# A change to a kernel

A Trainium2 kernel in raw Bass. Each change is traced through the code before it is run; then its result is given, and at the end why.

## The inputs

The reference program's inputs, by name, type and shape:

~~~text
x: float32 [8, 256, 256]
ctx_1024: float32 [8, 256, 256]
g_xattn: float32 [2]
g_ffn: float32 [2]
L0_xattn_ln_l_w: float32 [256]
L0_xattn_ln_l_b: float32 [256]
L0_xattn_ln_c_w: float32 [256]
L0_xattn_ln_c_b: float32 [256]
L0_xattn_Wq: float32 [256, 1024]
L0_xattn_Wkv: float32 [256, 2048]
L0_xattn_Wo: float32 [1024, 256]
L0_xattn_bo: float32 [256]
L0_ffn_wg: float32 [32, 256]
L0_ffn_w1: float32 [32, 256, 256]
L0_ffn_w2: float32 [32, 256, 256]
L0_ffn_w3: float32 [32, 256, 256]
L0_ffn_sw1: float32 [256, 256]
L0_ffn_sw2: float32 [256, 256]
L0_ffn_sw3: float32 [256, 256]
L1_xattn_Wq: float32 [256, 256]
L1_xattn_bq: float32 [256]
L1_xattn_Wk: float32 [256, 256]
L1_xattn_bk: float32 [256]
L1_xattn_Wv: float32 [256, 256]
L1_xattn_bv: float32 [256]
L1_xattn_Wo: float32 [256, 256]
L1_xattn_bo: float32 [256]
L1_xattn_rel: float32 [16, 65]
L1_ffn_weight: float32 [256, 256]
~~~

## The kernel

This version passes the check below. Parts that the changes do not touch are left out, as marked.

~~~python
from contextlib import ExitStack
import numpy as np
import concourse.bass as bass
from concourse import mybir
P = 128
ALU = mybir.AluOpType
ACT = mybir.ActivationFunctionType
F32 = mybir.dt.float32
F32R = mybir.dt.float32r
U32 = mybir.dt.uint32
AX = mybir.AxisListType
EPS = 1e-5
# ... lines 13 to 23 left out
):
    B, S, D = x.shape
    INNER = Wq.shape[1]
    H0, D0 = 16, INNER // 16
    PAIRS = H0 // 2
    E, F = wg.shape[0], w1.shape[2]
# ... lines 30 to 32 left out
    T = S // P
    C = D // P
    CAP = int(1.25 * N * K / E)
    H1 = rel.shape[0]
    DK = D // H1
    WIDTH = rel.shape[1] - 1
# ... lines 39 to 41 left out
    scratch_rel = nc.dram_tensor("scratch_rel", [H1, P, 4 * P - 1], F32, kind="Internal").ap()
    scratch_xe = nc.dram_tensor("scratch_xe", [E * CAP, D], F32, kind="Internal").ap()
    scratch_oe = nc.dram_tensor("scratch_oe", [E * CAP, D], F32, kind="Internal").ap()
    with stack as keep:
        def alloc(where):
            def sb(name, shape, dt=F32):
                return where.enter_context(nc.sbuf_tensor(name, shape, dt))
            return sb
        sb = alloc(keep)
        ident = sb("ident", [P, P])
# ... lines 52 to 76 left out
    def sb(n, shape, dt=F32):
        return phase.enter_context(nc.sbuf_tensor(f"{name}_{n}", shape, dt))
    def ps(n, shape, dt=F32):
        return phase.enter_context(nc.psum_tensor(f"{name}_{n}", shape, dt))
    def sem(n):
        return keep.enter_context(nc.semaphore(f"{name}_{n}"))
# ... lines 83 to 99 left out
        self.engine, self.sem, self.per_round = engine, sem, per_round
# ... lines 101 to 108 left out
class Router:
    def __init__(self, nc, keep, env):
        E, K, G, LG, T, C, D, S = (env[k] for k in ("E", "K", "G", "LG", "T", "C", "D", "S"))
        self.nc, self.env = nc, env
        own_sb, _, sem = make_tools(nc, keep, keep, "r")
        carve = env["carve"]
        def sb(name, shape, dt=F32):
            return carve(shape, dt)
# ... lines 117 to 119 left out
        self.before = sb("before", [P, P])
# ... lines 121 to 172 left out
        self.tables_ready = sem("tables_ready")
        self.wgT_ready = sem("wgT_ready")
        self.E, self.K, self.G, self.LG, self.T, self.C, self.S = E, K, G, LG, T, C, S
# ... lines 176 to 191 left out
        nc, T = self.nc, self.T
# ... lines 193 to 199 left out
    def normalise(self, b, p):
        nc, T = self.nc, self.T
        self.dve.wait_ge(self.rstd_ready, b + 1)
        for t in range(T):
            nc.vector.tensor_scalar(self.xf[p][:, t, :], self.rows(b, t),
                                    self.moments[:, t, 0:1], self.rstd[:, t:t + 1], ALU.subtract, ALU.mult).then_inc(self.xf_ready, 1)
    def shift(self, b, logits, freed=None):
        nc, T, E = self.nc, self.T, self.E
# ... lines 208 to 211 left out
        nc.vector.tensor_tensor(self.logits[:], raw, self.neg_max[:].unsqueeze(2).to_broadcast([P, T, E]), ALU.add).then_inc(self.shifted_ready, 1)
# ... lines 213 to 216 left out
        nc, T, E, G, LG = self.nc, self.T, self.E, self.G, self.LG
# ... lines 218 to 235 left out
        nc, T, E, K, G = self.nc, self.T, self.E, self.K, self.G
# ... lines 237 to 257 left out
    def index(self, b, p, places, freed=None):
        nc, T, E, K, CAP = self.nc, self.T, self.E, self.K, self.CAP
# ... lines 260 to 274 left out
        self.own.done(nc.vector.tensor_tensor(self.weight[:], self.etop[:, :, 0:K], self.rwsum[:].unsqueeze(2).to_broadcast([P, T, K]), ALU.mult))
        self.step(nc.vector.tensor_scalar(self.away[:], self.fits[:], -FAR, FAR, ALU.mult, ALU.add))
        nc.vector.tensor_tensor(self.send_index[p][:], self.kept[:], self.away[:], ALU.add).then_inc(self.index_ready, 1)
# ... lines 278 to 280 left out
    def tables(self, pool):
        nc = self.nc
        nc.gpsimd.iota(self.count_e[:], [[1, self.E]], base=0, channel_multiplier=0,
                       allow_small_or_imprecise_dtypes=True).then_inc(self.tables_ready, 1)
        nc.gpsimd.memset(self.ones[:], 1.0).then_inc(self.tables_ready, 1)
        nc.gpsimd.memset(self.earlier[:, 0, :], 0.0).then_inc(self.tables_ready, 1)
        pool.wait_ge(self.tables_ready, 3)
        nc.gpsimd.affine_select(out=self.before[:], in_=self.ones[:], compare_op=ALU.is_gt, fill=0.0, base=0,
                                pattern=[[1, P]], channel_multiplier=-1).then_inc(self.tables_ready, 1)
    def rstds(self, pool, b, p):
        nc, T, eps, neg_half = self.nc, self.T, self.env["eps"], self.env["neg_half"]
        pool.wait_ge(self.moments_ready, T * (b + 1))
        nc.gpsimd.tensor_tensor(self.var_eps[:], self.moments[:, :, 1], eps[:, 0:T], ALU.add).then_inc(self.own_pool, 1)
# ... lines 294 to 308 left out
    def take_turned(self, act, b, bank):
        act.wait_ge(self.turned, b + 1)
        self.nc.scalar.copy(self.env["xfT_all"][:, :, self.S * b:self.S * (b + 1)], bank.rearrange("p (c s) -> p c s", c=self.C)).then_inc(self.xfT_ready, 1)
# ... lines 312 to 314 left out
    def turn(self, pe, b, p, bank):
        pe.wait_ge(self.xf_ready, self.T * (b + 1))
        for c in range(self.C):
            for t in range(self.T):
                ins = self.nc.tensor.transpose(bank[:, c * self.S + t * P:c * self.S + (t + 1) * P],
                                               self.xf[p][:, t, c * P:(c + 1) * P], self.env["ident"][:])
# ... lines 321 to 329 left out
    def count_places(self, pe, b, places):
        pe.wait_ge(self.chosen_ready, b + 1)
        pe.wait_ge(self.places_used, b)
        T = self.T
        self.nc.tensor.matmul(places, self.before[:], self.chosen[:].rearrange("p t e -> p (t e)"), start=True, stop=False)
        self.nc.tensor.matmul(places, self.ones[:], self.earlier[:, 0:T, :].rearrange("p t e -> p (t e)"), start=False, stop=True).then_inc(self.places_ready, 1)
def xattn0(nc, keep, env):
# ... lines 337 to 339 left out
    ident, gates, tgates, neg_half = env["ident"], env["gates"], env["tgates"], env["neg_half"]
    eps, x_all = env["eps"], env["x_all"]
    scratch_rel, scratch_xe = env["scratch_rel"], env["scratch_xe"]
    B, D, INNER, T, C, PAIRS, D0, H0 = (env[k] for k in ("B", "D", "INNER", "T", "C", "PAIRS", "D0", "H0"))
    H1, WIDTH, E, CAP, router, wg = (env[k] for k in ("H1", "WIDTH", "E", "CAP", "router", "wg"))
    sw1, sw2, sw3, s1, s2, s3, shared_loaded = (env[k] for k in ("sw1", "sw2", "sw3", "s1", "s2", "s3", "shared_loaded"))
    S = T * P
# ... lines 347 to 353 stand in the diff
        ps_scores = ps("scores", [P, 2, 2, T, S])
        ps_pv = ps("pv", [P, 512])
        ps_sums = ps("sums", [P, 512])
        ps_work = ps("work", [P, 2, 512])
        w2 = [[sb(f"w{n}_{part}", [P, C, INNER], F32R) for part in ("hi", "lo")] for n in ("q", "k", "v")]
        wo = sb("wo", [P, PAIRS, D])
# ... lines 360 to 369 left out
        turned2 = {n: [sb(f"{n}T_{part}", [P, C, S], F32R) for part in ("hi", "lo")] for n in ("ctx", "lat")}
        qT0, kT0 = sb("qT0", [P, PAIRS, S]), sb("kT0", [P, PAIRS, S])
        v0 = sb("v0", [P, T, H0, D0])
        probs = sb("probs", [P, 2, 2, T, S])
        qT1, kT1 = sb("qT1", [P, PAIRS, S]), sb("kT1", [P, PAIRS, S])
        v1 = sb("v1", [P, T, H0, D0])
# ... lines 376 to 385 stand in the diff
        zeros = sb("zeros", [P, ZR * D])
        qkT = {"q": (qT0, qT1), "k": (kT0, kT1)}
# ... lines 388 to 398 stand in the diff
        w_hi = sem("w_hi")
        w_lo = sem("w_lo")
        wo_loaded = sem("wo_loaded")
        params_loaded = sem("params_loaded")
        inputs_loaded = [sem(f"inputs_loaded{i}") for i in range(2)]
        rel_stored = sem("rel_stored")
        zeroed = sem("zeroed")
        consts_ready = sem("consts_ready")
        tables_ready = sem("tables_ready")
# ... lines 408 to 416 left out
        ready = {n: sem(f"{n}_in_bank") for n in ("ctx", "lat", "projection", "late")}
        bank_free = [sem(f"bank_free{i}") for i in range(2)]
        turned_out = sem("turned_out")
        front_hi = sem("front_hi")
        front_lo = sem("front_lo")
        scores_ready = sem("scores_ready")
        exp_ready = sem("exp_ready")
# ... lines 424 to 441 stand in the diff
        for i, use in enumerate([(n, 0) for n in FIRST] + [u for b in range(B) for j in range(PAIRS) for u in uses_at(b, j)] + [(n, LAST) for n in LATE]):
            where[use] = (i % 2, i // 2)
        nth = {}
        for b in range(B):
            projections = FIRST[2:] if b == 0 else [n for n, of, _ in USES if of == 1][2:]
            for names in (projections, LATE):
                for i, n in enumerate(names):
                    nth[n, b] = len(names) * b + i + 1
        def wait_emptied(eng, name, b):
            k, nth_of_bank = where[name, b]
            eng.wait_ge(bank_free[k], nth_of_bank + 1)
        block = phase.enter_context(nc.Block())
        @block.sync
        def _(sp):
# ... lines 456 to 474 left out
            sp.dma_start(scratch_rel, relpad.unsqueeze(1).to_broadcast([H1, P, 4 * P - 1])).then_inc(rel_stored, 16)
            for b in range(B):
# ... lines 477 to 480 left out
                if b == 0:
                    sp.wait_ge(rel_stored, 16)
# ... lines 483 to 488 left out
        def _(pool):
            nc.gpsimd.memset(ident[:], 0.0).then_inc(consts_ready, 1)
# ... lines 491 to 494 left out
            nc.gpsimd.affine_select(out=ident[:], in_=ident[:], compare_op=ALU.not_equal, fill=1.0, base=0,
# ... lines 496 to 498 left out
            def rstds(b, part):
# ... lines 500 to 502 left out
                own.done(nc.gpsimd.tensor_tensor(var_eps[:, lo:hi], moments[:, lo:hi, 1], eps[:, lo:hi], ALU.add))
# ... lines 504 to 511 left out
            for b in range(B):
                for j in range(PAIRS):
# ... lines 514 to 517 left out
                    if 2 <= b < LAST and j >= 6:
                        send(b - 2, 2 * (j - 6))
                        send(b - 2, 2 * (j - 6) + 1)
                    if b >= 1 and j == (4 if b == LAST else 5):
                        router.rstds(pool, b - 1, (b - 1) % 2)
                    if b == LAST and j == 4:
# ... lines 524 to 527 left out
            for n in range(4, 8):
                send(LAST - 2, n)
            for n in range(8):
                send(LAST - 1, n)
        @block.vector
        def _(dve):
            own = Ordered(dve, dve_steps, 4 * T)
            def front(b, step):
# ... lines 536 to 544 left out
                elif step == 1:
                    dve.wait_ge(rstd_ready, 2 * b + 1)
                    dve.wait_ge(ready["lat"], b)
                    for t in range(T):
                        own.done(nc.vector.tensor_scalar(xn[:, t, :], x_all[:, T * b + t, :], moments[:, t, 0:1], rstd[:, t:t + 1],
                                                         ALU.subtract, ALU.mult))
                elif step == 2:
# ... lines 552 to 555 left out
                    dve.wait_ge(ready["ctx"], b)
                    for t in range(T):
                        nc.vector.tensor_scalar(cn[:, t, :], cin[p][:, t, :], moments[:, T + t, 0:1], rstd[:, T + t:T + t + 1],
                                                ALU.subtract, ALU.mult).then_inc(cn_ready, 1)
                    for t in range(T):
                        nc.vector.bn_aggr(moments[:, 2 * T + t, :], stats[:, 2 * T + t, :]).then_inc(moments_ready, 1)
                else:
                    dve.wait_ge(rstd_ready, 2 * b + 2)
                    for t in range(T):
                        m = 2 * T + t
                        nc.vector.tensor_scalar(xn[:, t, :], xn[:, t, :], moments[:, m, 0:1], rstd[:, m:m + 1],
                                                ALU.subtract, ALU.mult).then_inc(xn_ready, 1)
            def clip(g):
                dve.wait_ge(exp_ready, g + 1)
                nc.vector.tensor_scalar(probs[:, g % 2], probs[:, g % 2], float(np.exp(CLIP)), float(np.exp(-CLIP)),
                                        ALU.min, ALU.max).then_inc(clip_ready, 1)
            def take(name, b):
                k, _ = where[name, b]
                bank = ps_work[:, k, :]
                if name in ("ctx", "lat"):
# ... lines 576 to 591 stand in the diff
                    t = int(name[1])
                    dve.wait_ge(ready["late"], nth[name, b])
                    dve.wait_ge(xb_ready, b + 1)
                    nc.vector.scalar_tensor_tensor(x_all[:, T * b + t, :], bank[:, 0:D], tgates[:, 0:1], x_all[:, T * b + t, :],
                                                   ALU.mult, ALU.add).then_inc(bank_free[k], 1)
                    if t == T - 1:
                        wait_emptied(dve, "y0", b)
                        wait_emptied(dve, "y1", b)
                        dve.sem_inc(x_updated, 1)
                elif name == "places":
# ... lines 602 to 618 stand in the diff
                            router.experts(b - 2)
                    for name, of in uses_at(b, j):
                        if (name, of) not in early:
                            take(name, of)
                    if j == 2 and b >= 1:
                        with_bias(b - 1)
# ... lines 625 to 630 left out
                    if j == (4 if last else 6) and b >= 1:
                        router.normalise(b - 1, (b - 1) % 2)
                    if j >= 5 and b + 2 < B:
                        front(b + 2, j - 4)
                    if j == 6 and last:
                        router.groups(b - 1)
# ... lines 637 to 648 stand in the diff
            for step in range(4):
                front(0, step)
            take("ctx", 0)
            take("lat", 0)
            nc.vector.memset(relpad, 0.0).then_inc(relpad_steps, 1)
            dve.wait_ge(relpad_steps, 1)
            lead = P + P // 2 - 1
            nc.vector.tensor_scalar(relpad[:, lead:lead + WIDTH + 1], rel_in[:], -1.0, None, ALU.mult).then_inc(relpad_steps, 1)
            for n in range(3):
                dve.wait_ge(w_hi, n + 1)
                nc.vector.tensor_tensor(w2[n][1][:], w_rows[n], w2[n][0][:].bitcast(F32), ALU.subtract).then_inc(w_lo, 1)
            for step in range(4):
                front(1, step)
            clip(0)
# ... lines 663 to 668 stand in the diff
            router.moments_of(LAST)
        @block.scalar
        def _(act):
            def take(name, b):
                k, _ = where[name, b]
                bank = ps_work[:, k, :]
                if name in ("ctx", "lat"):
                    n = ("ctx", "lat").index(name)
                    act.wait_ge(ready[name], b + 1)
# ... lines 678 to 682 left out
                    act.sem_inc(bank_free[k], 1)
                    nc.scalar.copy(turned2[name][0][:], turned[:]).then_inc(front_hi, 1)
                elif name[0] in "qk":
                    act.wait_ge(ready["projection"], nth[name, b])
                    m = 2 * int(name[1])
                    nc.scalar.copy(qkT[name[0]][b % 2][:, m:m + 2, :].rearrange("p m s -> p (m s)"), bank).then_inc(bank_free[k], 1)
                elif name[0] == "v":
                    act.wait_ge(ready["projection"], nth[name, b])
                    t, half = divmod(int(name[1]), 2)
                    hs = H0 // 2
                    nc.scalar.copy(v_heads[b % 2][:, t, half * hs:(half + 1) * hs, :], bank.rearrange("p (h d) -> p h d", d=D0)).then_inc(bank_free[k], 1)
                elif name == "xf":
                    router.take_turned(act, b, bank)
                    act.wait_ge(router.xfT_ready, b + 1)
                    act.sem_inc(bank_free[k], 1)
# ... lines 698 to 712 stand in the diff
                        take("ctx", b + 1)
                    if j + 2 < PAIRS or b < LAST:
                        exp(PAIRS * b + j + 2)
                    outputs(b, j)
                    for name, of in uses_at(b, j):
                        if name != "ctx":
# ... lines 719 to 724 left out
            nc.scalar.copy(router.wgT, ps_work[:, 1, 0:C * E].rearrange("p (c e) -> p c e", c=C)).then_inc(router.wgT_ready, 1)
            take("ctx", 0)
            take("lat", 0)
            for n in range(3):
                act.wait_ge(w_loaded[n], 16)
                nc.scalar.copy(w2[n][0][:], w_rows[n]).then_inc(w_hi, 1)
# ... lines 731 to 737 left out
        def _(pe):
# ... lines 739 to 742 left out
            def use(name, b):
                k, nth_of_bank = where[name, b]
                pe.wait_ge(bank_free[k], nth_of_bank)
                bank = ps_work[:, k, :]
                if name in ("ctx", "lat"):
                    rows = {"ctx": cn, "lat": xn}[name]
                    pe.wait_ge({"ctx": cn_ready, "lat": xn_ready}[name], T * (b + 1))
                    for c in range(C):
                        for t in range(T):
                            ins = nc.tensor.transpose(bank[:, c * S + t * P:c * S + (t + 1) * P], rows[:, t, c * P:(c + 1) * P], ident[:])
                    ins.then_inc(ready[name], 1)
                elif name[0] in "qk" and name[1:]:
                    src, w = {"q": ("lat", w2[0]), "k": ("ctx", w2[1])}[name[0]]
                    pe.wait_ge(front_lo, 2 * b + ("ctx", "lat").index(src) + 1)
# ... lines 757 to 763 left out
                    ins.then_inc(ready["projection"], 1)
                elif name[0] == "v":
                    pe.wait_ge(front_lo, 2 * b + 1)
                    if b == 0:
                        pe.wait_ge(w_lo, 3)
                    t, half = divmod(int(name[1]), 2)
                    for c in range(C):
# ... lines 771 to 781 stand in the diff
                            ins = nc.tensor.matmul(bank[:, i * S:(i + 1) * S], pick[:, 2 * j:2 * j + 2, :].rearrange("p h d -> p (h d)"), rinv2[part],
                                                   start=(part == 0), stop=(part == 1))
                    ins.then_inc(ready["late"], 1)
                elif name[0] == "y":
                    t = int(name[1])
                    if t == 0:
                        wait_emptied(pe, "r2", b)
                        wait_emptied(pe, "r3", b)
                    if b == 0:
                        pe.wait_ge(wo_loaded, 16)
                    for m in range(PAIRS):
                        o = oT_late[:, m - OWN, :] if m >= OWN else oT_own[b % 2][:, m, :]
                        ins = nc.tensor.matmul(bank[:, 0:D], o[:, t * P:(t + 1) * P], wo[:, m, :], start=(m == 0), stop=(m == PAIRS - 1))
                    ins.then_inc(ready["late"], 1)
                elif name == "xf":
                    router.turn(pe, b, b % 2, bank)
                elif name == "logits":
# ... lines 799 to 801 left out
            def scores(b, j):
                g = PAIRS * b + j
# ... lines 804 to 808 left out
                for h in range(2):
                    rows = slice(h * D0, (h + 1) * D0)
# ... lines 811 to 814 left out
            def values(b, j):
                g = PAIRS * b + j
                pe.wait_ge(clip_ready, g + 1)
                pe.wait_ge(o_out, OUTS * b + j)
                if j == 0:
                    for n in range(4):
# ... lines 821 to 834 stand in the diff
                        scores(b, j + 2)
                    elif b < LAST:
                        scores(b + 1, j + 2 - PAIRS)
                    if j == 0 and b < LAST:
                        use("ctx", b + 1)
                    values(b, j)
# ... lines 841 to 846 stand in the diff
                ins = nc.tensor.transpose(ps_work[:, 1, c * E:(c + 1) * E], wg_rows[:, c * P:(c + 1) * P], ident[0:E, 0:E])
            ins.then_inc(wg_turned, 1)
            pe.wait_ge(router.wgT_ready, 1)
            for name in FIRST:
                use(name, 0)
            pe.wait_ge(router.tables_ready, 4)
            pe.wait_ge(tables_ready, 4)
# ... lines 854 to 857 left out
            for name in LATE:
                use(name, LAST)
def moe(nc, keep, env):
    w1, w2, w3, s1, s2, s3, router, xfT = (env[k] for k in ("w1", "w2", "w3", "s1", "s2", "s3", "router", "xfT_all"))
    shared_loaded = env["shared_loaded"]
    x_all, ident, tgates = (env[k] for k in ("x_all", "ident", "tgates"))
    scratch_xe, scratch_oe = env["scratch_xe"], env["scratch_oe"]
    E, CAP, NT, D, F, C = (env[k] for k in ("E", "CAP", "NT", "D", "F", "C"))
    Wq1, bq1, Wk1, bk1, Wv1, bv1, Wo1, bo1, sign_w = (env[k] for k in ("Wq1", "bq1", "Wk1", "bk1", "Wv1", "bv1", "Wo1", "bo1", "sign_w"))
    l1_parts, swT, sel, b_cols, b_neg, bv_row, bo1_g = (env[k] for k in ("l1_parts", "swT", "sel", "b_cols", "b_neg", "bv_row", "bo1_g"))
    DK, SCALE1, H1, rel_bias, scratch_rel = (env[k] for k in ("DK", "SCALE1", "H1", "rel_bias", "scratch_rel"))
# ... lines 869 to 872 left out
    LAST = env["B"] - 1
    assert (LAST % 2, NG) == (1, 4)
    tails = ((0, 2, P), (2, 3, CAP - 2 * P))
    with ExitStack() as phase:
        sb, ps, sem = make_tools(nc, phase, keep, "m")
# ... lines 878 to 880 left out
        T = NT // env["B"]
        turned_rows = ps_turn[:, 0, :]
        logits, places = ps_turn[:, 1, 0:T * E], ps_turn[:, 0, 0:T * E]
# ... lines 884 to 949 left out
        def _(sp):
# ... lines 951 to 968 left out
            sp.dma_start(rel_bias[:], bass.AP(scratch_rel.tensor, P - 1, [[4 * P - 2, P], [P * (4 * P - 1), H1], [1, 3 * P]])).then_inc(bias_loaded, 16)
            sp.wait_ge(bias_loaded, 16)
            for p in range(2):
                router.wait_sent(sp, LAST - 1 + p, p)
# ... lines 973 to 990 left out
        def _(pool):
            router.rstds(pool, LAST, 1)
            router.send(pool, LAST, 1)
            for p in range(2):
                router.wait_sent(pool, LAST - 1 + p, p)
            def low_w3(e, p):
                pool.wait_ge(w13_hi, 2 * (e + 1))
                nc.gpsimd.tensor_tensor(w13_2[p][1][1][:], w3s[p][:], w13_2[p][1][0][:].bitcast(F32), ALU.subtract).then_inc(w3_lo, 1)
            def split_w2(e, p):
# ... lines 1000 to 1004 left out
                nc.gpsimd.tensor_tensor(w2_2[p][1][:], w2s[p][:], w2_2[p][0][:].bitcast(F32), ALU.subtract).then_inc(w2_lo, 1)
# ... lines 1006 to 1022 left out
        def _(dve):
            router.on_vector(dve)
            def layer1_selectors():
# ... lines 1026 to 1030 left out
                for (n, part), at in blocks.items():
                    for k in at:
                        nc.vector.tensor_copy(sel[n][part][:, :, :, k, :], ident[:].rearrange("p (m h i) -> p m h i", m=4, h=2)).then_inc(sel_ready, 1)
            def layer1_weights():
# ... lines 1035 to 1041 left out
                nc.vector.tensor_tensor(sw_sign, sw_pos, sw_neg, ALU.subtract).then_inc(sign_ready, 1)
                for n in l1_parts:
                    nc.vector.tensor_copy(l1_parts[n][0][:], l1_rows[n][:]).then_inc(hi_ready, 1)
                for i, n in enumerate(l1_parts):
                    dve.wait_ge(hi_ready, i + 1)
                    nc.vector.tensor_tensor(l1_parts[n][1][:], l1_rows[n][:], l1_parts[n][0][:].bitcast(F32), ALU.subtract).then_inc(lo_ready, 1)
            def low_w1(e, p):
                dve.wait_ge(w13_hi, 2 * e + 1)
                nc.vector.tensor_tensor(w13_2[p][0][1][:], w1s[p][:], w13_2[p][0][0][:].bitcast(F32), ALU.subtract).then_inc(w1_lo, 1)
            def add_shared(g):
                for half in range(2):
                    dve.wait_ge(z_ready, 2 * g + half + 1)
                    t = g * TG + 2 * half
                    at = x_all[:, t:t + 2, :].rearrange("p t d -> p (t d)")
                    nc.vector.scalar_tensor_tensor(out=at, in0=ps_out[:, half, :], scalar=tgates[:, 2:3], in1=at,
                                                   op0=ALU.mult, op1=ALU.add).then_inc(z_out, 1)
            def shared_a(g):
# ... lines 1059 to 1061 left out
                for m in range(FC):
                    nc.vector.scalar_tensor_tensor(out=act_a[:, m, :], in0=act_t[:, m, :], scalar=1.0, in1=ps_h[:, 0, m, :],
                                                   op0=ALU.add, op1=ALU.mult).then_inc(sh_a, 1)
# ... lines 1065 to 1091 left out
            def gate(e):
                dve.wait_ge(tanh_ready, e + 1)
                dve.wait_ge(gated_lo, e)
                for m in range(FC):
                    nc.vector.scalar_tensor_tensor(out=e_a[:, m, :], in0=e_tanh[:, m, :], scalar=1.0, in1=ps_h[:, 0, m, 0:CAP],
                                                   op0=ALU.add, op1=ALU.mult).then_inc(a_ready, 1)
# ... lines 1098 to 1102 left out
            def low_inputs(e, p):
                dve.wait_ge(xeT_hi, e + 1)
                nc.vector.tensor_tensor(xeT2[p][1][:], ps_turn[:, :, 0:CAP], xeT2[p][0][:].bitcast(F32), ALU.subtract).then_inc(xeT_lo, 1)
            def low_gated(e, p):
                dve.wait_ge(gated_hi, e + 1)
                nc.vector.tensor_tensor(gated2[p][1][:], e_gated[:], gated2[p][0][:].bitcast(F32), ALU.subtract).then_inc(gated_lo, 1)
# ... lines 1109 to 1118 left out
        def _(act):
# ... lines 1120 to 1123 left out
            def high_weights(e, p):
                act.wait_ge(w13_loaded[p], 16 * (e - p) + 32)
                for n, w in enumerate((w1s, w3s)):
                    nc.scalar.copy(w13_2[p][n][0][:], w[p][:]).then_inc(w13_hi, 1)
# ... lines 1128 to 1135 left out
            nc.scalar.copy(swT[:].rearrange("p c s -> p (c s)"), turned_rows).then_inc(swT_ready, 1)
            shared(3)
            def take_inputs(e, p):
                act.wait_ge(e_turned, e + 1)
                nc.scalar.copy(xeT2[p][0][:], ps_turn[:, :, 0:CAP]).then_inc(xeT_hi, 1)
            def high_gated(e, p):
                act.wait_ge(gated_ready, FC * (e + 1))
                nc.scalar.copy(gated2[p][0][:], e_gated[:]).then_inc(gated_hi, 1)
# ... lines 1144 to 1146 left out
            def put_outputs(e, p):
                for n, (lo, hi, rows) in enumerate(tails):
# ... lines 1149 to 1151 left out
                    nc.scalar.copy(oe[p][0:rows, lo:hi, :], ps_out[0:rows, n, 0:(hi - lo) * D].rearrange("p (c d) -> p c d", d=D)).then_inc(oe_ready, 1)
# ... lines 1153 to 1171 left out
        def _(pe):
# ... lines 1173 to 1197 left out
            pe.wait_ge(router.xfT_ready, LAST + 1)
# ... lines 1199 to 1204 left out
            pe.wait_ge(router.places_used, LAST + 1)
# ... lines 1206 to 1249 left out
            pe.wait_ge(router.index_ready, LAST + 1)
# ... lines 1251 to 1266 left out
def xattn1(nc, keep, env):
    ctx_in, out = env["ctx_in"], env["out"]
    w2, swT, sel, b_cols, b_neg, bv_row, bo_g = (env[k] for k in ("l1_parts", "swT", "sel", "b_cols", "b_neg", "bv_row", "bo1_g"))
    x_all, ident, neg_half, eps, tgates, rel_bias = (env[k] for k in ("x_all", "ident", "neg_half", "eps", "tgates", "rel_bias"))
    row_index, row_weight, scratch_oe = env["row_index"], env["row_weight"], env["scratch_oe"]
    B, T, C, D, K, DK = (env[k] for k in ("B", "T", "C", "D", "K", "DK"))
    H = env["H1"]
    S = T * P
    GR = P // 32
    M = H // 2
    STRIP = P // GR
    SLOTS = 2 * GR
    BY_DVE = (1, 4, 7, 10, 13)
    WORK = 3
    with ExitStack() as phase:
        sb, ps, sem = make_tools(nc, phase, keep, "c")
# ... lines 1283 to 1307 left out
        probs = carve([P, 2, T, S])
        rinv = sb("rinv", [P, T, H])
        pT = sb("pT", [P, SLOTS, T, S])
        o_parts = sb("o_parts", [P, H // GR, S])
        USES = (("ctx", True, 0), ("oj0", False, 2), ("oj1", False, 2), ("k", True, 2), ("o", False, 4), ("x", True, 4), ("y", False, 6),
# ... lines 1313 to 1322 left out
        ready = {u[0]: sem(f"{u[0]}_in_bank") for u in USES if len(u[0]) != 2 or u[0][0] not in "qk"}
        stack_in_bank = sem("stack_in_bank")
        STACKS = [u[0] for u in USES if u[0] not in ready]
        hi_out = {n: sem(f"{n}_hi_out") for n in ("ctx", "k", "o", "x3", "x", "q")}
        bank_free = [sem(f"bank_free{i}") for i in range(WORK)]
# ... lines 1328 to 1371 left out
        def _(sp):
# ... lines 1373 to 1378 left out
            sp.wait_ge(ready["ctx"], 1)
            load(1)
            with sp.Fori(1, B // 2) as i:
                for p in range(2):
                    b = 2 * i + p
                    sp.wait_ge(ready["ctx"], b)
# ... lines 1385 to 1391 left out
        def _(pool):
            oc = Ordered(pool, own_combine, 2)
            def gather(b):
                pool.wait_ge(gathered, 16 * T * K * b)
                pool.wait_ge(summed, b)
# ... lines 1397 to 1404 left out
            def combine(b, p):
# ... lines 1406 to 1415 left out
                nc.gpsimd.tensor_tensor(x2[p][:], rows[:, :, 0, :], rows[:, :, 1, :], ALU.add).then_inc(summed, 1)
            def rstds(b, late):
                mine = (own_front_rstd, own_late_rstd)[late]
                pool.wait_ge((f_moments, l_moments)[late], T * (b + 1))
                nc.gpsimd.tensor_tensor(var_eps[:, late, :], moments[:, late, :, 1], eps[:, 0:T], ALU.add).then_inc(mine, 1)
                pool.wait_ge(mine, b + 1)
                nc.gpsimd.tensor_tensor(rstd[:, late, :], var_eps[:, late, :], neg_half[:, 0:T], ALU.pow).then_inc((f_rstd, l_rstd)[late], 1)
            def with_bias(b, p):
                pool.wait_ge(x2_ready, T * (b + 1))
                nc.gpsimd.tensor_tensor(xb[p][:], x2[p][:], bo_g[:].unsqueeze(1).to_broadcast([P, T, D]), ALU.add).then_inc(xb_ready, 1)
# ... lines 1426 to 1454 left out
        def _(dve):
            of = Ordered(dve, own_front, T)
            ol = Ordered(dve, own_late, T)
            def front(b, p, step=None):
                if step in (None, 0):
                    dve.wait_ge(summed, b + 1)
                    of.start(b)
                    for t in range(T):
                        nc.vector.scalar_tensor_tensor(out=x2[p][:, t, :], in0=x2[p][:, t, :], scalar=tgates[:, 2:3],
                                                       in1=x_all[:, bass.ds(T * b + t, 1), :].rearrange("p t d -> p (t d)"),
                                                       op0=ALU.mult, op1=ALU.add).then_inc(x2_ready, 1)
# ... lines 1466 to 1474 left out
                if step in (None, 3):
                    dve.wait_ge(f_rstd, b + 1)
                    dve.wait_ge(ready["x"], b)
                    for t in range(T):
                        nc.vector.tensor_scalar(xn[:, t, :], x2[p][:, t, :], moments[:, 0, t, 0:1], rstd[:, 0, t:t + 1],
                                                ALU.subtract, ALU.mult).then_inc(xn_ready, 1)
            def late(b, p, step=None):
# ... lines 1482 to 1491 left out
                if step in (None, 2):
                    dve.wait_ge(l_rstd, b + 1)
                    dve.wait_ge(ready["x3"], b)
                    for t in range(T):
                        nc.vector.tensor_scalar(x3n[:, t, :], x3[p][:, t, :], moments[:, 1, t, 0:1], rstd[:, 1, t:t + 1],
                                                ALU.subtract, ALU.mult).then_inc(x3n_ready, 1)
            def take(name, b, p):
                if name not in STACKS:
                    bank = ps_work[:, BANK[name], :]
                    free = bank_free[BANK[name]]
                    if name in ("ctx", "x3", "x", "o"):
                        dve.wait_ge(hi_out[name], b + 1)
                        hi, lo = turned2[name]
                        nc.vector.tensor_tensor(lo[:].rearrange("p c s -> p (c s)"), bank, hi[:].bitcast(F32).rearrange("p c s -> p (c s)"),
                                                ALU.subtract).then_inc(free, 1)
# ... lines 1507 to 1514 left out
                    elif name == "v":
                        dve.wait_ge(ready["v"], b + 1)
                        dve.wait_ge(pv_ready, groups(b - 2, H - 1))
                        nc.vector.tensor_tensor(v_cols[p][:, :, :, 0:DK], bank.rearrange("p (t h d) -> p t h d", t=T, d=DK),
                                                bv_row[:].rearrange("p (h d) -> p h d", d=DK).unsqueeze(1).to_broadcast([P, T, H, DK]),
                                                ALU.add).then_inc(v_ready, 1)
                        dve.wait_ge(v_ready, b + 1)
                        dve.sem_inc(free, 1)
                    elif name in ("oj0", "oj1"):
                        t = int(name[2])
                        joined = bank[:, 0:H * (DK + 1)].rearrange("p (h d) -> p h d", d=DK + 1)
                        dve.wait_ge(ready[name], b + 1)
                        nc.vector.reciprocal(rinv[:, t, :], joined[:, :, DK]).then_inc(rinv_ready, 1)
                        dve.wait_ge(rinv_ready, T * b + t + 1)
                        dve.wait_ge(ready["o"], b)
                        nc.vector.tensor_tensor(o_rows[:, t, :].rearrange("p (h d) -> p h d", d=DK), joined[:, :, 0:DK],
                                                rinv[:, t, :].unsqueeze(2).to_broadcast([P, H, DK]), ALU.mult).then_inc(free, 1)
                    elif name == "y":
                        dve.wait_ge(ready["y"], b + 1)
# ... lines 1534 to 1541 left out
                    else:
                        dve.wait_ge(ready["ff"], b + 1)
                        for t in range(T):
                            nc.vector.scalar_tensor_tensor(out=x3[p][:, t, :], in0=bank[:, t * D:(t + 1) * D], scalar=tgates[:, 3:4],
                                                           in1=x3[p][:, t, :], op0=ALU.mult, op1=ALU.add).then_inc(fin_ready, 1)
# ... lines 1547 to 1644 left out
        def _(pe):
# ... lines 1646 to 1726 left out
            def scores(b, p, h):
                m, at = h // 2, slice(64 * (h % 2), 64 * (h % 2) + 64)
# ... lines 1729 to 1812 left out
~~~

## The check

Each version is built for the chip and then run in the instruction-level simulator with its race detector on. The run must end, and the outputs must be finite and agree with the reference within bounds. A version can fail by a data race, a semaphore race, a deadlock, NaN or inf, wrong values, a read of memory that it has not written, or a refusal by the build. The simulator fills memory that was never written with NaN and refuses most reads of bytes that still belong to an earlier tile.

## Change 1, to the kernel above

~~~diff
--- before.py
+++ after.py
@@ -347,7 +347,7 @@
     SC = D0 ** -0.5
     STRIP = P // 4
     OWN = 6
-    OUTS = PAIRS + 1
+    OUTS = PAIRS
     LAST = B - 1
     with ExitStack() as phase:
         sb, ps, sem = make_tools(nc, phase, keep, "a")
@@ -376,10 +376,10 @@
         oT_own = [sb(f"oT{i}", [P, OWN, S]) for i in range(2)]
         oT_late = sb("oT_late", [P, PAIRS - OWN, S])
         prep = sb("prep", [P, 4, S])
-        ones_at = sb("ones_at", [P, 2 * STRIP - 1])
-        fold = sb("fold", [P, PAIRS, 2])
-        pick = sb("pick", [H0, H0, D0], F32R)
-        rinv_parts = sb("rinv_parts", [H0, 2, S], F32R)
+        TWOS = PAIRS // 2
+        ones_at = sb("ones_at", [P, 2 * TWOS - 1 + STRIP - TWOS])
+        pick = sb("pick", [P, H0, D0], F32R)
+        rinv_parts = sb("rinv_parts", [P, 2, S], F32R)
         rel_in = sb("rel_in", [H1, WIDTH + 1])
         ZR = 2
         ZERO_DMAS = E * CAP // (P * ZR)
@@ -388,11 +388,10 @@
         v_heads = (v0, v1)
         w_rows = [a.rearrange("p (c n) -> p c n", c=C) for a in
                   (qT1[:].rearrange("p m s -> p (m s)"), probs[:].rearrange("p a b t s -> p (a b t s)"), v1[:].rearrange("p t h d -> p (t h d)"))]
-        relpad = prep[0:H1, 0:2, :].rearrange("p m s -> p (m s)")[:, 0:4 * P - 1]
+        relpad = oT_own[1][0:H1, 0:2, :].rearrange("p m s -> p (m s)")[:, 0:4 * P - 1]
         bo_row = prep[:, 2, :]
         wg_rows = prep[0:E, 3, :]
-        sums = prep[:, 0, :]
-        rinv = prep[0:H0, 2, :]
+        both_tiles = prep[:].rearrange("p (k h) s -> p k h s", h=2)
         rinv2 = [rinv_parts[:, part, :] for part in range(2)]
         wg_turned = sem("wg_turned")
         w_loaded = [sem(f"w{n}_loaded") for n in "qkv"]
@@ -424,18 +423,20 @@
         clip_ready = sem("clip_ready")
         pv_ready = sem("pv_ready")
         o_out = sem("o_out")
+        added = sem("added")
+        summed = sem("summed")
         rinv_ready = sem("rinv_ready")
         x_updated = sem("x_updated")
         pair_o, row_sums = ps_pv[:, 0:S], ps_sums[:, 0:S]
         x_rows = x.rearrange("b (t p) d -> b p t d", p=P)
         c_rows = ctx_in.rearrange("b (t p) d -> b p t d", p=P)
-        USES = (("ctx", 1, 0), ("lat", 1, 0), ("k0", 1, 0), ("fold", -1, 1), ("q0", 1, 1), ("r0", -1, 2), ("r1", -1, 2), ("k1", 1, 2),
+        USES = (("ctx", 1, 0), ("lat", 1, 0), ("k0", 1, 0), ("q0", 1, 1), ("r0", -1, 2), ("r1", -1, 2), ("k1", 1, 2),
                 ("r2", -1, 3), ("r3", -1, 3), ("q1", 1, 3), ("y0", -1, 4), ("k2", 1, 4), ("y1", -1, 5), ("q2", 1, 5), ("places", -2, 5),
                 ("k3", 1, 6), ("q3", 1, 6), ("v0", 1, 6), ("xf", -1, 6), ("v1", 1, 7), ("v2", 1, 7), ("v3", 1, 7), ("logits", -1, 7))
-        USES_LAST = (("fold", -1, 0), ("r0", -1, 1), ("r1", -1, 1), ("places", -2, 1), ("r2", -1, 2), ("r3", -1, 2), ("y0", -1, 3), ("y1", -1, 3),
+        USES_LAST = (("r0", -1, 1), ("r1", -1, 1), ("places", -2, 1), ("r2", -1, 2), ("r3", -1, 2), ("y0", -1, 3), ("y1", -1, 3),
                      ("xf", -1, 5), ("logits", -1, 5), ("places", -1, 7))
         FIRST = ("ctx", "lat", "q0", "k0", "q1", "k1", "q2", "k2", "q3", "k3", "v0", "v1", "v2", "v3")
-        LATE = ("fold", "r0", "r1", "r2", "r3", "y0", "y1")
+        LATE = ("r0", "r1", "r2", "r3", "y0", "y1")
         def uses_at(b, j):
             return [(n, b + of) for n, of, at in (USES if b < LAST else USES_LAST) if at == j and 0 <= b + of < B]
         where = {}
@@ -576,16 +577,10 @@
                     dve.wait_ge(front_hi, 2 * b + ("ctx", "lat").index(name) + 1)
                     hi, lo = turned2[name]
                     nc.vector.tensor_tensor(lo[:], turned[:], hi[:].bitcast(F32), ALU.subtract).then_inc(front_lo, 1)
-                elif name == "fold":
-                    dve.wait_ge(ready["late"], nth[name, b])
-                    nc.vector.reciprocal(rinv, bank[0:H0, 0:S]).then_inc(bank_free[k], 1)
-                    wait_emptied(dve, name, b)
-                    nc.vector.tensor_copy(rinv2[0], rinv).then_inc(rinv_ready, 1)
-                    dve.wait_ge(rinv_ready, 2 * b + 1)
-                    nc.vector.tensor_tensor(rinv2[1], rinv, rinv2[0].bitcast(F32), ALU.subtract).then_inc(rinv_ready, 1)
                 elif name[0] == "r":
                     n = int(name[1])
                     dve.wait_ge(ready["late"], nth[name, b])
+                    dve.wait_ge(o_out, OUTS * (b + 1))
                     o = (oT_late[:] if n == 3 else oT_own[b % 2][:, 2 * n:2 * n + 2, :]).rearrange("p m s -> p (m s)")
                     nc.vector.tensor_tensor(o, o, bank, ALU.mult).then_inc(bank_free[k], 1)
                 elif name[0] == "y":
@@ -602,17 +597,31 @@
                     router.index(b, b % 2, bank[:, 0:T * E], bank_free[k])
                 elif name == "logits":
                     router.shift(b, bank[:, 0:T * E], bank_free[k])
+            def add_tiles(g):
+                dve.wait_ge(clip_ready, g + 1)
+                dve.wait_ge(summed, g // 2)
+                nc.vector.tensor_tensor(both_tiles[:, g % 2], probs[:, g % 2, :, 0, :], probs[:, g % 2, :, 1, :], ALU.add).then_inc(added, 1)
+            def reciprocals(b):
+                dve.wait_ge(summed, TWOS * (b + 1))
+                nc.vector.reciprocal(row_sums, row_sums).then_inc(rinv_ready, 1)
+                dve.wait_ge(rinv_ready, 3 * b + 1)
+                nc.vector.tensor_copy(rinv2[0], row_sums).then_inc(rinv_ready, 1)
+                dve.wait_ge(rinv_ready, 3 * b + 2)
+                nc.vector.tensor_tensor(rinv2[1], row_sums, rinv2[0].bitcast(F32), ALU.subtract).then_inc(rinv_ready, 1)
             def with_bias(b):
                 at = x_all[:, T * b:T * (b + 1), :]
                 nc.vector.tensor_tensor(at, at, bo_g[:].unsqueeze(1).to_broadcast([P, T, D]), ALU.add).then_inc(xb_ready, 1)
             def slot(b):
                 last = b == LAST
                 for j in range(PAIRS):
+                    add_tiles(PAIRS * b + j)
                     early = [(n, of) for n, of in uses_at(b, j) if n in ("ctx", "r0", "r1", "r2", "r3")]
                     for name, of in early:
                         take(name, of)
                     if j + 2 < PAIRS or not last:
                         clip(PAIRS * b + j + 2)
+                    if j == 0 and b >= 1:
+                        reciprocals(b - 1)
                     if j == 0 and b >= 2:
                         router.groups(b - 2)
                         if last:
@@ -637,12 +646,12 @@
                         router.experts(b - 1)
             router.on_vector(dve)
             dve.wait_ge(consts_ready, 5)
-            halves = ident[:].rearrange("p (h t j) -> p t j h", h=2, t=2)
-            nc.vector.tensor_tensor(fold[:], halves[:, 0, 0:PAIRS, :], halves[:, 1, 0:PAIRS, :], ALU.add).then_inc(tables_ready, 1)
-            nc.vector.tensor_copy(pick[:], ident[0:H0, 0:H0].unsqueeze(2).to_broadcast([H0, H0, D0])).then_inc(tables_ready, 1)
-            nc.vector.memset(ones_at[:], 0.0).then_inc(tables_ready, 1)
-            dve.wait_ge(tables_ready, 3)
-            nc.vector.memset(ones_at[:, STRIP - 1:STRIP], 1.0).then_inc(tables_ready, 1)
+            nc.vector.tensor_copy(pick[:].rearrange("p (r s) d -> p s r d", s=4),
+                                  ident[:].rearrange("p (s r) -> p s r", s=4)[:, :, 0:TWOS].unsqueeze(3).to_broadcast([P, 4, TWOS, D0])).then_inc(tables_ready, 1)
+            nc.vector.memset(ones_at[:], 1.0).then_inc(tables_ready, 1)
+            dve.wait_ge(tables_ready, 2)
+            nc.vector.memset(ones_at[:, 0:TWOS - 1], 0.0).then_inc(tables_ready, 1)
+            nc.vector.memset(ones_at[:, TWOS:2 * TWOS - 1], 0.0).then_inc(tables_ready, 1)
             dve.wait_ge(gates_ready, 1)
             nc.vector.tensor_scalar(bo_g[:], bo_row, tgates[:, 0:1], None, ALU.mult).then_inc(tables_ready, 1)
             dve.wait_ge(tables_ready, 5)
@@ -663,6 +672,7 @@
             clip(1)
             for b in range(B):
                 slot(b)
+            reciprocals(LAST)
             with_bias(LAST)
             for name in LATE:
                 take(name, LAST)
@@ -698,15 +708,14 @@
             def exp(g):
                 act.wait_ge(scores_ready, g + 1)
                 act.wait_ge(pv_ready, max(g - 1, 0))
+                act.wait_ge(added, max(g - 1, 0))
                 nc.scalar.activation(probs[:, g % 2], ps_scores[:, g % 2], ACT.Exp, scale=SC).then_inc(exp_ready, 1)
             def outputs(b, j):
                 act.wait_ge(pv_ready, PAIRS * b + j + 1)
                 o = oT_late[:, j - OWN, :] if j >= OWN else oT_own[b % 2][:, j, :]
+                if (b, j) == (1, 0):
+                    act.wait_ge(rel_stored, 16)
                 nc.scalar.copy(o, pair_o).then_inc(o_out, 1)
-                if j == PAIRS - 1:
-                    if b == 0:
-                        act.wait_ge(rel_stored, 16)
-                    nc.scalar.copy(sums, row_sums).then_inc(o_out, 1)
             def slot(b):
                 for j in range(PAIRS):
                     if j == 0 and b < LAST:
@@ -771,11 +780,8 @@
                         ins = product(bank, [a[:, c, t * P:(t + 1) * P] for a in turned2["ctx"]],
                                       [w[:, c, half * 512:(half + 1) * 512] for w in w2[2]], c == 0, c == C - 1)
                     ins.then_inc(ready["projection"], 1)
-                elif name == "fold":
-                    pe.wait_ge(o_out, OUTS * (b + 1))
-                    nc.tensor.matmul(bank[0:H0, 0:S], fold[:].rearrange("p j h -> p (j h)"), sums, start=True, stop=True).then_inc(ready["late"], 1)
                 elif name[0] == "r":
-                    pe.wait_ge(rinv_ready, 2 * (b + 1))
+                    pe.wait_ge(rinv_ready, 3 * (b + 1))
                     for i in range(2):
                         j = 2 * int(name[1]) + i
                         for part in range(2):
@@ -821,14 +827,19 @@
                         wait_emptied(pe, f"v{n}", b)
                 for t in range(T):
                     for h in range(2):
-                        nc.tensor.matmul(pair_o[h * D0:(h + 1) * D0, :], v_heads[b % 2][:, t, 2 * j + h, :], probs[:, j % 2, h, t, :],
+                        ins = nc.tensor.matmul(pair_o[h * D0:(h + 1) * D0, :], v_heads[b % 2][:, t, 2 * j + h, :], probs[:, j % 2, h, t, :],
                                          start=(t == 0), stop=(t == T - 1))
-                for h in range(2):
-                    for t in range(T):
-                        at = STRIP * (2 * h + t)
-                        ins = nc.tensor.matmul(row_sums[at:at + STRIP, :], ones_at[:, STRIP - 1 - j:2 * STRIP - 1 - j], probs[:, j % 2, h, t, :],
-                                               start=(j == 0), stop=(j == PAIRS - 1))
                 ins.then_inc(pv_ready, 1)
+            def sums(b, i):
+                pe.wait_ge(added, PAIRS * b + 2 * i + 2)
+                if i == 0:
+                    pe.wait_ge(rinv_ready, 3 * b)
+                for k in range(2):
+                    for h in range(2):
+                        at = STRIP * (2 * k + h)
+                        ins = nc.tensor.matmul(row_sums[at:at + STRIP, :], ones_at[:, TWOS - 1 - i:TWOS - 1 - i + STRIP], both_tiles[:, k, h, :],
+                                               start=(i == 0), stop=(i == TWOS - 1))
+                ins.then_inc(summed, 1)
             def slot(b):
                 for j in range(PAIRS):
                     if j + 2 < PAIRS:
@@ -841,6 +852,8 @@
                     for name, of in uses_at(b, j):
                         if name != "ctx":
                             use(name, of)
+                    if j % 2:
+                        sums(b, j // 2)
             pe.wait_ge(consts_ready, 5)
             pe.wait_ge(params_loaded, 16 * 9)
             for c in range(C):
~~~

### Trace

**Step 1. The hunks, in order.**
- `OUTS` goes from PAIRS + 1 to PAIRS (semaphore o_out).
- `fold` goes. `ones_at` becomes `2 * TWOS - 1 + STRIP - TWOS` wide, and `pick` and `rinv_parts` grow to 128 partitions.
- `relpad` moves from prep to oT_own[1]. `both_tiles` views all of prep. `sums` and `rinv` go.
- Semaphores `added` and `summed` are new. "fold" leaves USES, USES_LAST and LATE.
- Vector: the fold take goes, the r take waits on o_out, `add_tiles` and `reciprocals` are added, and the tables are rebuilt.
- Scalar: exp waits on added, and the row_sums copy goes.
- TensorE: the row-sum matmuls leave `values` for `sums(b, i)`, called after odd j.

**Step 2. Shapes.** H0 = 16 and PAIRS = 8. Two heads fill pair_o, so D0 = 64; TWOS = 4 and STRIP = 32. `ones_at` is 7 + 28 = 35 columns, against 63 before. `pick` stays 16·64·4 = 4096 bytes per partition and `rinv_parts` keeps its row. The row bytes here do not grow, so space is not a question.

**Step 3. Does ones_at select the right row?** It is set to 1 everywhere, then 0 in columns 0:3 and 4:7, which leaves column 3 and columns 7 to 34 at 1. `sums` takes `ones_at[:, TWOS - 1 - i:TWOS - 1 - i + STRIP]`.
- i = 0: columns 3:35. Row 0 gets 1, rows 1 to 3 get 0, rows 4 to 31 get 1.
- i = 1: columns 2:34. Row 1 gets 1, rows 0, 2 and 3 get 0.
- i = 3: columns 0:32. Row 3 gets 1, rows 0 to 2 and 4 to 6 get 0, rows 7 and up get 1.

So rows 0 to 3 each hold one i. Could the unused rows be zero and their reciprocals inf, which pick would turn into NaN as 0·inf? Every row from 4 up receives the i = 0 term, a sum of clipped exponentials, so it is positive and finite. The fill with ones closes this.

**Step 4. Does pick match that layout?** Row `STRIP * (2 * k + h) + i` holds pair j = 2i + k, so head 2j + h = 4i + 2k + h. `pick` splits heads as (r s) with s = 4 and copies ident[p, 32s + r] into head 4r + s. With s = 2k + h and r = i the two agree. The copy has three free dims on both sides: output steps 64, 256, 1 and input steps 32, 1, 0. The r matmul is then K = 128, stationary 128 columns, moving 256, both F32R.

**Step 5. Tables and their waits.** `pick` and the whole memset make tables_ready 2, the two zero memsets wait for 2 and make 4, and bo_g makes 5. TensorE still has `pe.wait_ge(tables_ready, 4)`. All increments come from one strict FIFO engine, so 4 means both zero fills. Pick reads ident after `dve.wait_ge(consts_ready, 5)`.

**Step 6. prep and relpad.** Tile 0 of `both_tiles` is prep rows 0 and 1, which relpad has left. Tile 1 is rows 2 and 3, still bo_row and wg_rows. Can add_tiles(1) overwrite them too early? bo_row is read by the Vector op that makes bo_g, and `dve.wait_ge(tables_ready, 5)` follows it. wg_rows is read by TensorE transposes that precede the scores. add_tiles(1) waits clip_ready 2, hence exp and scores, and matmuls complete in program order. Both readers are finished.

relpad now lies in oT_own[1] rows 0 and 1, 511 of 512 words. The first later write there is outputs(1, 0), and `if (b, j) == (1, 0):` waits rel_stored 16 on ScalarE before the copy. Later j follow on the same engine.

**Step 7. probs and both_tiles reuse.** exp(g) overwrites the probs slot of g − 2. It needs values(g − 2), which is pv_ready g − 1, and add_tiles(g − 2), which is added g − 1; both waits are present. For g = 0 and 1 they are 0. add_tiles(g) overwrites tile g % 2, last read by sums number g//2 − 1, whose completion makes summed = g//2. At g = 2 the wait is 1, at g = 8 it is 4, at g = 9 it is still 4: each is exact. sums(b, i) waits added 8b + 2i + 2, so both tiles are written. add_tiles waits clip_ready g + 1 before reading the clipped values.

**Step 8. row_sums.** sums(b, 0) waits rinv_ready 3b before its start matmul, which covers all three Vector accesses of batch b − 1. reciprocals(b) waits summed 4(b + 1), and no matmul of b + 1 can enter that bank until rinv_ready is 3(b + 1). The four start matmuls lie in four 32-partition quadrants, and the Trainium skill's PSUM page makes the cleared region bank × quadrants written, so none spoils another.

In-place reciprocal has one PSUM input and fp32 output. The subtraction has one PSUM and one SBUF input, legal under the same page. The chain waits at 3b + 1 and 3b + 2 cover its read-after-writes.

rinv2 is rewritten in slot b + 1, while its readers were the r matmuls of b − 1 in slot b. Vector took all of those after ready["late"], so the rewrite follows them.

**Step 9. Waits that fold carried.** Fold ordered oT before the r products through `o_out`. Now r has `dve.wait_ge(o_out, OUTS * (b + 1))`, and ScalarE gives 8 per batch. `values` waits OUTS * b + j, the outputs of all earlier pairs, so pair_o is free. ready["late"] now gets 6 per batch, and nth uses len(LATE) = 6 in order r0 to r3, y0, y1, as USES does. Bank parity changes, but `where` is rebuilt from the same lists and every user looks it up. FIRST is still 14 long.

oT_late is rewritten at j = 6, after pv_ready from values that TensorE issues after y1 at j = 5.

**Step 10. Can the new waits form a cycle?** Slot j = 0, batch b: Vector's add_tiles(8b) waits summed 4b, from sums(b − 1, 3) at TensorE's slot end j = 7. That needs added 8b, given at the start of Vector's slot j = 7, and the uses there (v1 to v3, logits), emptied by ScalarE and Vector within j = 7. ScalarE's exp(8b + 1) there needs added 8b as well, already given.

Middle trip, j = 2: Vector's early take of r0 needs rinv_ready 3b, made in its own j = 0; TensorE reaches r0 after sums(b, 0), which needs added 8b + 2 from the start of Vector's j = 1.

Last batch: r0 and r1 are at j = 1, after reciprocals(LAST − 1) at j = 0. xf at j = 5 needs normalise, which Vector issues at j = 4. After the slot, reciprocals(LAST) waits summed 4B, from sums at j = 7 after places, which Vector takes at j = 7. Then TensorE's LATE r waits 3B. Every edge points backwards.

**Step 11. Unseen lines.** The bodies of scores and the Pool waits are left out; no printed change alters the Pool waits' semaphore targets.

**Step 12. Weighing.** No fault was found. The riskiest new access is the in-place reciprocal on the row_sums bank beside TensorE's next accumulation; `pe.wait_ge(rinv_ready, 3 * b)` closes it. The garbage rows are closed by the ones fill. The forecast is that the version will pass.

Verdict before the run: it passes the check (chance of passing: 85 in 100).

### Result

The version passed the check.

## Why change 1 passed

A near version failed with a data race:

~~~text
RaceCondition: Single-core race (core 0)
READ(a_oT_late) without proper synchronization with prior op WRITE(a_oT_late) which is Activation instruction #291, but this READ is only synchronized with Activation instructions through #290.
Prior Instruction I-2539 : ACT TensorCopy wait:S[a_pv_ready]>=64 out=[dt.float32@a_oT_late_set+256:[[512, 128], [1, 256]]] in=[dt.float32@a_pv_set:[[512, 128], [1, 256]]]  update:S[a_o_out]++1
Current Instruction I-1781 : DVE TensorTensor wait:S[a_late_in_bank]>=46 out=[dt.float32@a_oT_late_set:[[512, 128], [1, 512]]] in=[dt.float32@a_oT_late_set:[[512, 128], [1, 512]], dt.float32@a_work_set:[[1024, 128], [1, 512]]] op=AluOpType.mult  update:S[a_bank_free0]++1
~~~

From that version to this one:

~~~diff
--- before.py
+++ after.py
@@ -581,4 +581,5 @@
                     n = int(name[1])
                     dve.wait_ge(ready["late"], nth[name, b])
+                    dve.wait_ge(o_out, OUTS * (b + 1))
                     o = (oT_late[:] if n == 3 else oT_own[b % 2][:, 2 * n:2 * n + 2, :]).rearrange("p m s -> p (m s)")
                     nc.vector.tensor_tensor(o, o, bank, ALU.mult).then_inc(bank_free[k], 1)
~~~

The place most easily broken is the order between the last output copy and the r3 product. Before the change, TensorE's fold waited `pe.wait_ge(o_out, OUTS * (b + 1))`, and the r products followed it. Now the reciprocals hang on `summed`, and no row-sum wait names o_out.

For most batches TensorE's order still covers it: r is used in slot b + 1, after `values` has waited `OUTS * b + j` for that later batch. The last batch has no later `values`. There `values` for pair 7 waits o_out 63, which covers pairs 0 to 6 only.

The near version's message names exactly this pair. ACT's copy with `wait:S[a_pv_ready]>=64` is pair 7 of batch 7, writing `a_oT_late_set+256`. The DVE multiply with `a_late_in_bank>=46` is r3 of batch 7 (6·7 + 4). DVE was ordered through #290, likely the pair 6 copy, but not #291.

The added `dve.wait_ge(o_out, OUTS * (b + 1))` asks for 64, and the copies raise o_out one at a time on one engine, so 64 includes pair 7. The deciding rule, from the message and the code: a read must be ordered behind the write's completion, and pv_ready shows only that the copy may start. The simulator's pass settles nothing about a chip.

The trace in hindsight. The forecast was right. Step 9 decided it: it saw that fold had ordered oT through o_out and closed the loss with the new r wait at 8 per batch. It did not notice that only r3 of the last batch depends on that wait, and step 12 named the row_sums bank as the riskiest access instead.

The row sizes in step 2 recount correctly, 35 against 63 columns and 4096 bytes.

Step 11 rested on left-out lines for scores and Pool. The result settles the doubts on cycles and table layout for this check.

To carry over. When a removed instruction carried a wait that ordered a later engine transitively, look for the trip with no following iteration, here the last batch, and require a wait there that covers the final write itself.
